# A change to a kernel

A Trainium2 kernel in Tile for eight cores. Each change is traced through the code before it is run; then its result is given, and at the end why.

## The inputs

From the reference program:

~~~python
kernel_name = 'mk_xattn_seq_d1_seqx_r4_8824ba'
~~~

The reference program's inputs, by name, type and shape, before any split over the cores:

~~~text
x: bfloat16 [8, 512, 320]
ctx_2048: bfloat16 [8, 64, 512]
fside_S_0: bfloat16 [512]
L0_xattn_W_q: bfloat16 [320, 320]
L0_xattn_W_k: bfloat16 [512, 320]
L0_xattn_W_v: bfloat16 [512, 320]
L0_xattn_W_k_ip: bfloat16 [512, 320]
L0_xattn_W_v_ip: bfloat16 [512, 320]
L0_xattn_W_out: bfloat16 [320, 320]
L0_xattn_b_out: bfloat16 [320]
~~~

## The kernel

This version passes the check below.

~~~python
import numpy as np
import ml_dtypes
from concourse import mybir
from concourse.masks import make_identity
from concourse.libnrt import PhysicalAddress, logical_to_physical_core_id
from concourse.kernels.custom_comms.operand import get_peer_info
ET = mybir.EngineType
AF = mybir.ActivationFunctionType
ALU = mybir.AluOpType
AX = mybir.AxisListType
BF = mybir.dt.bfloat16
F32 = mybir.dt.float32
H, DH, T, NIP = 20, 16, 60, 4
NPAIR = H // 2
C = 320
E = 512
NJ = 4
ORDER = """
xt0 fill xe0 ctT fill fill ctE1 fill ctE0 kp sqc q0 kbm G np qe0 xt1 xt3 rn gse xt2 xe1 rl sx00 g2 xe3 sx01 q1
vb2 mx00 xe2 q3 mx02 qe1 mx03 ipk mx01 qe3 sx10 kse sx11 mt0 kipm mx10 q2 mte0 mx12 ipv mx13 fmc qe2 st04 mx11
vse2 vipm sx20 mt1 ex00 V mx21 ex02 ex03 mx20 y00 mte1 y02 vse py00 st14 ex01 vb1 ys02 sx21 y01 ex10 mx22 wfm
py02 ex11 py01 y10 ex12 mx23 u0 ex13 py10 sx31 wfe mt2 ue0 y12 mx32 u1 mte2 mx33 ys12 sx30 st24 ue1 mx30 py12
y11 ex22 mx31 is0 n0a ex21 is1 n0b py11 mt3 sqP is3 ex20 y21 recP n1b mte3 n1a ex23 py21 y20 to1 is2 y22 wmP
py20 u2 wlP to0 ota1 py22 n2a sq2 ue2 fill ote1 ota0 f1P n2b rec2 ote0 fpa1 f2P to2 wm2 f3P wl2 st34 f4P f12
feP f22 fpa0 ex30 c1P ex32 f32 c2P ota2 ex33 y30 f42 ex31 c30 y32 py30 ote2 otb0 y31 fe2 py32 otbe0 fpa2 fpb0
py31 n3b u3 ose0 c31 n3a c12 sq3 otb1 fill c22 fill otbe1 fill wm3 rec3 fill wl3 c32 fpb1 to3 otb2 fill ose1
fill f13 ota3 otbe2 fill f23 fpb2 ote3 f33 fill f43 ose2 fpa3 fe3 fill c13 fill fill c23 fill fill fill c33
fill otb3 fill fill otbe3 fill fill fpb3 ose3
""".split()
PAIR = (0, 1)
Y_ON_POOL = {(0, 2), (1, 2)}
TEXT_ON_POOL = {0, 1, 2}
X_EVAC = 'VVAA'
RESIDUAL = 'PE'
def input_shard_spec():
    return {
        "x": (("core_a", "core_b", "hbm"), None, None),
        "ctx_2048": (("core_a", "core_b", "hbm"), None, None),
    }
def _consts():
    p = np.arange(128)
    mask8 = (p[:, None] // 16 == np.arange(8)[None, :]).astype(np.float32)
    maskA = ((p[:, None] // 16) % 2 == np.arange(2)[None, :]).astype(np.float32)
    maskV = ((p[:, None] // 64 == np.arange(2)[None, :]) & (p[:, None] % 64 < T)).astype(np.float32)
    maskG = ((p[:, None] // 64 == p[None, :] // 64) & (p[:, None] % 64 < T) & (p[None, :] % 64 < T)).astype(np.float32)
    sel = np.zeros((4, 32, 3, 2, 64), np.float32)
    for g in range(4):
        for c in range(3 if g < 2 else 2):
            for i in range(2):
                sel[g, c * 2 + i, c, i, :T] = 1.0
    return np.concatenate([mask8, maskA, maskV, maskG, sel.reshape(128, 384)], 1).astype(ml_dtypes.bfloat16)
def kernel(tc, ins, outs):
    nc = tc.nc
    out = outs[0]
    x, ctx, fs = ins["x"], ins["ctx_2048"], ins["fside_S_0"]
    Wq, Wk, Wv = ins["L0_xattn_W_q"], ins["L0_xattn_W_k"], ins["L0_xattn_W_v"]
    Wki, Wvi, Wo, bo = (ins["L0_xattn_W_k_ip"], ins["L0_xattn_W_v_ip"], ins["L0_xattn_W_out"], ins["L0_xattn_b_out"])
    c_d = nc.inline_tensor(_consts(), name="c_const")
    with (
        tc.sbuf_pool(name="cst", bufs=1) as cp,
        tc.sbuf_pool(name="wk", bufs=4) as wp,
        tc.psum_pool(name="ps", bufs=8) as pp,
    ):
        def ct(shape, name, dt=BF):
            return cp.tile(shape, dt, name=name)
        def bank(dt=F32, name="bank"):
            return pp.tile([128, 512 if dt == F32 else 1024], dt, name=name, tag="b")
        xs = [ct([128, 2, 384], f"xs{h}") for h in range(2)]
        cx = ct([128, E // 2], "cx")
        wq = ct([128, 3, 384], "wq")
        wk = ct([128, 4, 384], "wk_")
        wv = ct([128, 4, C], "wv")
        wki = ct([128, 4, 384], "wki")
        wvi = ct([128, 4, 384], "wvi")
        wo = ct([128, 2, C], "wo")
        wo2 = ct([128, C], "wo2")
        cst = ct([128, 524], "cst")
        idt = ct([128, 128], "idt")
        fmb = ct([128, NJ], "fmb")
        fm = ct([128, NJ], "fm", F32)
        ident = idt[:]
        mask8 = cst[:, 0:8]
        maskA = cst[:, 8:10]
        maskV = cst[:, 10:12]
        maskG = cst[:, 12:140]
        sel = cst[:, 140:524].rearrange("p (c m) -> p c m", c=3)
        with tc.manual_schedule(engines={ET.PE, ET.DVE, ET.Activation, ET.Pool, ET.SP}):
            xv = x[0].rearrange("(p j) c -> p j c", j=NJ)
            nc.sync.dma_start(out=xs[0][:, 0, 0:C], in_=xv[:, 0, :])
            nc.scalar.dma_start(out=cx[:], in_=ctx[0].rearrange("t (h e) -> h t e", h=2))
            nc.scalar.preload_act_table_set("natural_log_exp_and_others")
            nc.sync.dma_start(out=wk[:, :, 0:C], in_=Wk.rearrange("(k p) c -> p k c", p=128))
            nc.sync.dma_start(out=wq[:, 0:2, 0:C], in_=Wq[0:256, :].rearrange("(k p) c -> p k c", p=128))
            nc.sync.dma_start(out=wq[0:64, 2, 0:C], in_=Wq[256:320, :])
            nc.sync.dma_start(out=cst[:], in_=c_d[:, :])
            nc.vector.memset(ident, 0.0)
            make_identity(nc, ident, nomemset=True)
            nc.sync.dma_start(out=xs[0][:, 1, 0:C], in_=xv[:, 1, :])
            nc.sync.dma_start(out=xs[1][:, :, 0:C], in_=xv[:, 2:4, :])
            nc.sync.dma_start(out=wv[:], in_=Wv.rearrange("(k p) c -> p k c", p=128))
            nc.sync.dma_start(out=wki[:, :, 0:C], in_=Wki.rearrange("(k p) c -> p k c", p=128))
            nc.sync.dma_start(out=wvi[:, :, 0:C], in_=Wvi.rearrange("(k p) c -> p k c", p=128))
            nc.sync.dma_start(out=wo[:], in_=Wo[0:256, :].rearrange("(k p) c -> p k c", p=128))
            nc.sync.dma_start(out=wo2[0:64, :], in_=Wo[256:320, :])
            nc.sync.dma_start(out=fmb[:], in_=fs.rearrange("(p j) -> p j", j=NJ))
            warm = ct([128, 512], "warm")
            nc.vector.memset(warm[:], 0.0)
            wb = bank(name="wb")
            for _ in range(4):
                nc.tensor.matmul(wb[:], lhsT=warm[:, 0:128], rhs=warm[:], start=True, stop=True)
            for h in range(2):
                nc.vector.memset(xs[h][:, :, C:384], 0.0)
            nc.vector.memset(wq[:, :, C:384], 0.0)
            nc.vector.memset(wq[64:128, 2, :], 0.0)
            nc.vector.memset(wk[:, :, C:384], 0.0)
            m = ct([128, NJ, 128], "m")
            nc.vector.memset(m[:], 0.0)
            oxt = [ct([128, 384], f"oxt{j}") for j in range(NJ)]
            nc.gpsimd.memset(wki[:, :, C:384], 0.0)
            nc.gpsimd.memset(wvi[:, :, C:384], 0.0)
            nc.gpsimd.memset(wo2[64:128, :], 0.0)
            nc.gpsimd.dma_start(out=wo2[125:126, :], in_=bo[None, :])
            ones = ct([128, 128], "ones")
            nc.gpsimd.memset(ones[:], 1.0)
            for j in range(NJ):
                nc.vector.memset(oxt[j][:, 380:384], 0.0)
                nc.vector.memset(oxt[j][:, 381:382], 1.0)
            kb = ct([128, 3, 2, 64], "kb")
            nc.vector.memset(kb[:, :, :, T:64], 0.0)
            cT = ct([128, 4, 2, 64], "cT")
            xT = [ct([128, 3, 128], f"xT{j}") for j in range(NJ)]
            qT = [ct([128, 3, 128], f"qT{j}") for j in range(NJ)]
            gs = ct([128, 128], "gs", F32)
            sqc = ct([128, 4, 4], "sqc")
            g2 = ct([128, 128], "g2")
            rn = ct([128, 4], "rn", F32)
            rn2 = ct([128, 4], "rn2", F32)
            vs = ct([128, C], "vs")
            vb = ct([128, NPAIR, 2, 21], "vb")
            tn = ct([128, 2, 4], "tn", F32)
            rt = ct([128, 4], "rt", F32)
            kip = ct([128, 3, 8, 4], "kip")
            vz = ct([128, 520], "vz")
            dv = ct([128, 3, 3], "dv")
            nc.gpsimd.memset(vz[:], 0.0)
            ips = [ct([128, 12], f"ips{i}") for i in range(2)]
            rv = [ct([128, 8, C], f"rv{j}") for j in range(NJ)]
            B = {}
            ops = {}
            def flat(ap):
                return ap.rearrange("p a b -> p (a b)")
            WCH = [0, 2, 1, 3]
            def ctT():
                B["ct"] = bank(BF, "ctp")
                for k in range(2):
                    nc.tensor.transpose(B["ct"][:, k * 128:(k + 1) * 128], cx[:, k * 128:(k + 1) * 128], ident)
            ops["ctT"] = ctT
            ctv = lambda: B["ct"][:, 0:256].rearrange("p (k t) -> p k t", k=4)
            ops["ctE0"] = lambda: nc.vector.tensor_copy(cT[:, :, 0, :], ctv())
            ops["ctE1"] = lambda: nc.vector.tensor_copy(cT[:, :, 1, :], ctv())
            def kp():
                B["kp"] = bank(name="kp")
                for c in range(3):
                    for k in range(4):
                        nc.tensor.matmul(B["kp"][:, c * 64:c * 64 + T], lhsT=wk[:, WCH[k], c * 128:(c + 1) * 128], rhs=cT[:, k, 0, 0:T], start=(k == 0), stop=(k == 3))
            ops["kp"] = kp
            def kbm():
                nc.vector.tensor_tensor(
                    out=kb[:, :, :, 0:T],
                    in0=B["kp"][:, 0:192].rearrange("p (c t) -> p c t", c=3)[:, :, 0:T].unsqueeze(2).to_broadcast([128, 3, 2, T]),
                    in1=maskA.unsqueeze(1).unsqueeze(3).to_broadcast([128, 3, 2, T]),
                    op=ALU.mult)
            ops["kbm"] = kbm
            def gram():
                B["gp"] = bank(name="gp")
                for k in range(4):
                    nc.tensor.matmul(B["gp"][:, 0:128], lhsT=cT[:, k], rhs=cT[:, k], start=(k == 0), stop=(k == 3))
            ops["G"] = gram
            ops["gse"] = lambda: nc.scalar.copy(gs[:], B["gp"][:, 0:128])
            ops["g2"] = lambda: nc.gpsimd.tensor_tensor(out=g2[:], in0=gs[:], in1=maskG, op=ALU.mult)
            ops["sqc"] = lambda: nc.gpsimd.tensor_tensor(out=sqc[:], in0=cT[:, :, 0, T:64], in1=cT[:, :, 0, T:64], op=ALU.mult)
            def ipn():
                B["np"] = bank(name="np_")
                for k in range(4):
                    nc.tensor.matmul(B["np"][:, 0:4], lhsT=ones[:], rhs=sqc[:, k, :], start=(k == 0), stop=(k == 3))
            ops["np"] = ipn
            ops["rn"] = lambda: nc.vector.tensor_scalar(rn[:], B["np"][:, 0:4], 1e-24, 4.0, ALU.max, ALU.mult)
            def rl():
                nc.scalar.activation(rn[:], rn[:], AF.Ln)
                nc.scalar.activation(rn2[:], rn[:], AF.Exp, scale=-0.5)
            ops["rl"] = rl
            def vproj():
                B["vp"] = bank(name="vp")
                for k in range(4):
                    nc.tensor.matmul(B["vp"][:, 0:C], lhsT=cT[:, k], rhs=wv[:, WCH[k], :], start=(k == 0), stop=(k == 3))
            ops["V"] = vproj
            ops["vse"] = lambda: nc.scalar.copy(vs[:], B["vp"][:, 0:C])
            def vb1():
                nc.gpsimd.tensor_tensor(
                    out=vb[:, :, :, 0:DH],
                    in0=vs[:].rearrange("p (a i d) -> p a i d", a=NPAIR, i=2),
                    in1=maskV.unsqueeze(1).unsqueeze(3).to_broadcast([128, NPAIR, 2, DH]),
                    op=ALU.mult)
                nc.gpsimd.tensor_copy(vb[:, :, :, 16], maskV.unsqueeze(1).to_broadcast([128, NPAIR, 2]))
            ops["vb1"] = vb1
            def vb2():
                nc.gpsimd.tensor_tensor(out=rt[:], in0=gs[:, T:64], in1=rn2[:], op=ALU.mult)
                nc.gpsimd.tensor_tensor(
                    out=tn[:], in0=rt[:].unsqueeze(1).to_broadcast([128, 2, 4]),
                    in1=maskV.unsqueeze(2).to_broadcast([128, 2, 4]), op=ALU.mult)
                nc.gpsimd.tensor_copy(vb[:, :, :, 17:21], tn[:].unsqueeze(1).to_broadcast([128, NPAIR, 2, 4]))
            ops["vb2"] = vb2
            def ip_ops(w, dst, i, mm, ev, mk):
                def f():
                    B["ip", i] = bank(name="ip")
                    for c in range(3):
                        for k in range(4):
                            nc.tensor.matmul(B["ip", i][:, c * 4:(c + 1) * 4], lhsT=w[:, WCH[k], c * 128:(c + 1) * 128], rhs=cT[:, k, 0, T:64], start=(k == 0), stop=(k == 3))
                ops[mm] = f
                ops[ev] = lambda: nc.scalar.copy(ips[i][:], B["ip", i][:, 0:12])
                if dst is not None:
                    ops[mk] = lambda: nc.gpsimd.tensor_tensor(
                        out=dst[:],
                        in0=ips[i][:].rearrange("p (c n) -> p c n", c=3).unsqueeze(2).to_broadcast([128, 3, 8, 4]),
                        in1=mask8.unsqueeze(1).unsqueeze(3).to_broadcast([128, 3, 8, 4]),
                        op=ALU.mult)
            ip_ops(wki, kip, 0, "ipk", "kse", "kipm")
            ip_ops(wvi, None, 1, "ipv", "vse2", None)
            def vipm():
                vv = ips[1][:].rearrange("p (c n) -> p c n", c=3)
                nc.gpsimd.tensor_tensor(out=dv[:], in0=vv[:, :, 0:3], in1=vv[:, :, 3:4].to_broadcast([128, 3, 3]), op=ALU.subtract)
                nc.gpsimd.tensor_tensor(
                    out=vz[:, 64:520].rearrange("p (c r) -> p c r", c=3)[:, :, 0:24].rearrange("p c (h n) -> p c h n", n=3),
                    in0=dv[:].unsqueeze(2).to_broadcast([128, 3, 8, 3]),
                    in1=mask8.unsqueeze(1).unsqueeze(3).to_broadcast([128, 3, 8, 3]),
                    op=ALU.mult)
                nc.gpsimd.tensor_copy(vz[:, 0:384].rearrange("p (c m) -> p c m", m=128)[:, :, 124], vv[:, :, 3])
            ops["vipm"] = vipm
            def wfm():
                B["wf"] = bank(name="wfp")
                for c in range(3):
                    nc.tensor.matmul(B["wf"][:, 0:C], lhsT=vz[:, c * 128:(c + 1) * 128], rhs=wo[:, c, :] if c < 2 else wo2[:], start=(c == 0), stop=(c == 2))
            ops["wfm"] = wfm
            ops["wfe"] = lambda: nc.scalar.copy(wo2[64:125, :], B["wf"][64:125, 0:C])
            def fmc():
                nc.gpsimd.tensor_copy(fm[:], fmb[:])
                for j in range(NJ):
                    nc.gpsimd.tensor_copy(oxt[j][:, 380:381], fmb[:, j:j + 1])
            ops["fmc"] = fmc
            ops["fill"] = lambda: nc.tensor.matmul(bank(name="fill")[:, 0:256], lhsT=warm[:, 0:128], rhs=warm[:, 0:256], start=True, stop=True)
            def width(g):
                return 384 if g < 2 else 256
            def chunks(g):
                return range(3 if g < 2 else 2)
            def row_ops(j):
                def xt():
                    B["xt", j] = bank(BF, "xtp")
                    for c in range(3):
                        nc.tensor.transpose(B["xt", j][:, c * 128:(c + 1) * 128], xs[j // 2][:, j % 2, c * 128:(c + 1) * 128], ident)
                ops[f"xt{j}"] = xt
                def xe():
                    src = B["xt", j][:, 0:384]
                    if X_EVAC[j] == "V":
                        nc.vector.tensor_copy(flat(xT[j][:]), src)
                    else:
                        nc.scalar.copy(flat(xT[j][:]), src)
                ops[f"xe{j}"] = xe
                def q():
                    B["q", j] = bank(name="qp")
                    for c in range(3):
                        for k in range(3):
                            nc.tensor.matmul(B["q", j][:, c * 128:(c + 1) * 128], lhsT=wq[:, k, c * 128:(c + 1) * 128], rhs=xT[j][:, k, :], start=(k == 0), stop=(k == 2))
                ops[f"q{j}"] = q
                ops[f"qe{j}"] = lambda: nc.scalar.copy(flat(qT[j][:]), B["q", j][:, 0:384])
                def groups(p, c):
                    return [g for g in ((2 * p, 2 * p + 1) if p < 2 else range(4)) if c in chunks(g)]
                def sx(p):
                    def f():
                        for g in groups(p, 0):
                            B["sx", j, g] = bank(name="sx")
                        for c in range(3):
                            for g in groups(p, c):
                                rows = slice(32 * g, 32 * g + 32)
                                nc.tensor.matmul(B["sx", j, g][:, c * 128:(c + 1) * 128], lhsT=qT[j][rows, c, :], rhs=kb[rows, c],
                                                 start=True, stop=True, tile_position=(32 * g, 0))
                    return f
                def mx(g):
                    nh = 6 if g < 2 else 4
                    return lambda: nc.vector.tensor_reduce(
                        out=m[:, j, 32 * g:32 * g + nh],
                        in_=B["sx", j, g][:, 0:nh * 64].rearrange("p (h t) -> p h t", t=64)[:, :, 0:T],
                        axis=AX.X, op=ALU.max, negate=True)
                def mt():
                    mtp = B["mt", j] = bank(BF, "mtp")
                    nc.tensor.transpose(mtp[:, 0:128], m[:, j, :], ident)
                ops[f"mt{j}"] = mt
                def mte():
                    B["mT", j] = wp.tile([128, 128], BF, name="mT")
                    nc.scalar.copy(B["mT", j][:], B["mt", j][:, 0:128])
                ops[f"mte{j}"] = mte
                def st(p):
                    def f():
                        for g in groups(p, 0):
                            B["st", j, g] = bank(name="st")
                        for c in range(3):
                            for first in (True, False):
                                for g in groups(p, c):
                                    rows = slice(32 * g, 32 * g + 32)
                                    nc.tensor.matmul(B["st", j, g][:, c * 128:(c + 1) * 128], lhsT=sel[rows, c, :] if first else kb[rows, c],
                                                     rhs=B["mT", j][rows, :] if first else qT[j][rows, c, :],
                                                     start=first, stop=not first, tile_position=(32 * g, 0))
                    return f
                def gcol(g):
                    return (min(g, 2), 256 if g == 3 else 0)
                def part(kind, g):
                    t, o = gcol(g)
                    if (kind, j, t) not in B:
                        B[kind, j, t] = wp.tile([128, 512 if t == 2 else 384], BF, name=f"{kind}{t}")
                    return B[kind, j, t][:, o:o + width(g)]
                def ex(g):
                    return lambda: nc.scalar.activation(part("pt", g), B["st", j, g][:, 0:width(g)], AF.Exp, scale=0.25)
                def y(g):
                    def f():
                        B["y", j, g] = bank(name="yp")
                        n = 512 if g == 2 else 384
                        nc.tensor.matmul(B["y", j, g][:, 0:n], lhsT=g2[:], rhs=B["pt", j, g][:], start=True, stop=True)
                    return f
                def ys(g):
                    def f():
                        B["ys", j, g] = wp.tile([128, 512], BF, name="ys")
                        n = 512 if g == 2 else 384
                        nc.scalar.copy(B["ys", j, g][:, 0:n], B["y", j, g][:, 0:n])
                    return f
                def py(g):
                    def f():
                        part("py", g)
                        n = 512 if g == 2 else 384
                        if (j, g) in Y_ON_POOL:
                            nc.gpsimd.tensor_tensor(out=B["py", j, g][:], in0=B["ys", j, g][:, 0:n], in1=B["pt", j, g][:], op=ALU.mult)
                        else:
                            nc.vector.tensor_tensor(out=B["py", j, g][:], in0=B["y", j, g][:, 0:n], in1=B["pt", j, g][:], op=ALU.mult)
                    return f
                for p, tag in enumerate("014"):
                    ops[f"sx{j}{tag}"] = sx(p)
                    ops[f"st{j}{tag}"] = st(p)
                for g in range(4):
                    ops[f"mx{j}{g}"] = mx(g)
                    ops[f"ex{j}{g}"] = ex(g)
                    ops[f"y{j}{g}"] = y(g)
                    ops[f"ys{j}{g}"] = ys(g)
                    ops[f"py{j}{g}"] = py(g)
                def u():
                    B["u", j] = bank(name="u")
                    for g in range(4):
                        for c in chunks(g):
                            pr = 4 * c + g
                            nc.tensor.matmul(B["u", j][:, pr * 42:(pr + 1) * 42], lhsT=part("pt", g)[:, c * 128:(c + 1) * 128], rhs=vb[:, pr], start=True, stop=True)
                ops[f"u{j}"] = u
                def ibank():
                    if ("ib", j) not in B:
                        t = bank(name="ib")
                        if j in PAIR:
                            for i, k in enumerate(PAIR):
                                B["ib", k] = (t[:, H * i:H * i + H], t[:, 40 + 80 * i:120 + 80 * i])
                            B["ibP"] = (t[:, 0:40], t[:, 40:200])
                        else:
                            B["ib", j] = B[f"ib{j}"] = (t[:, 0:H], t[:, 20:100])
                    return B["ib", j]
                def n2(gs_):
                    def f():
                        for g in gs_:
                            for c in chunks(g):
                                pr = 4 * c + g
                                nc.tensor.matmul(ibank()[0][:, 2 * pr:2 * pr + 2], lhsT=part("py", g)[:, c * 128:(c + 1) * 128], rhs=maskV, start=True, stop=True)
                    return f
                ops[f"n{j}a"] = n2((0, 1))
                ops[f"n{j}b"] = n2((2, 3))
                def ipsc():
                    for c in range(3):
                        nn = 32 if c < 2 else 16
                        nc.tensor.matmul(ibank()[1][:, 32 * c:32 * c + nn], lhsT=qT[j][:, c, :], rhs=flat(kip[:, c])[:, 0:nn], start=True, stop=True)
                ops[f"is{j}"] = ipsc
                oT = wp.tile([128, 3, 128], BF, name="oT")
                if j in PAIR:
                    i_ = PAIR.index(j)
                    ops[f"ue{j}"] = lambda: nc.scalar.copy(usP[:, 420 * i_:420 * (i_ + 1)], B["u", j][:, 0:420])
                elif j in TEXT_ON_POOL:
                    B[f"us{j}"] = wp.tile([128, H, DH], F32, name="us")
                    ops[f"ue{j}"] = lambda: nc.scalar.copy(B[f"us{j}"][:], B["u", j][:, 0:420].rearrange("p (h e) -> p h e", e=21)[:, :, 0:DH])
                def to():
                    dst = oxt[j][:, 0:C].rearrange("p (h d) -> p h d", d=DH)
                    if j in PAIR:
                        sl = slice(H * PAIR.index(j), H * PAIR.index(j) + H)
                        src, rr = usP[:].rearrange("p (h e) -> p h e", e=21)[:, sl, 0:DH], B["recP"][:, sl]
                    else:
                        src = B[f"us{j}"][:] if j in TEXT_ON_POOL else B["u", j][:, 0:420].rearrange("p (h e) -> p h e", e=21)[:, :, 0:DH]
                        rr = B[f"rec{j}"][:]
                    eng = nc.gpsimd if j in TEXT_ON_POOL else nc.vector
                    eng.tensor_tensor(out=dst, in0=src, in1=rr.unsqueeze(2).to_broadcast([128, H, DH]), op=ALU.mult)
                ops[f"to{j}"] = to
                def ota():
                    B["ota", j] = bank(BF, "ota")
                    for k in range(2):
                        nc.tensor.transpose(B["ota", j][:, k * 128:(k + 1) * 128], oxt[j][:, k * 128:(k + 1) * 128], ident)
                ops[f"ota{j}"] = ota
                ops[f"ote{j}"] = lambda: nc.scalar.copy(flat(oT[:, 0:2]), B["ota", j][:, 0:256])
                def fpa():
                    B["fp", j] = bank(name="fp")
                    for k in range(2):
                        nc.tensor.matmul(B["fp", j][:, 0:C], lhsT=oT[:, k, :], rhs=wo[:, k, :], start=(k == 0), stop=False)
                    for c in range(3 if RESIDUAL == "PE" else 0):
                        w_ = 128 if c < 2 else 64
                        nc.tensor.matmul(B["fp", j][:, c * 128:c * 128 + w_], lhsT=xT[j][:, c, :], rhs=ident[:, 0:w_], start=False, stop=False)
                ops[f"fpa{j}"] = fpa
                def otb():
                    B["otb", j] = bank(BF, "otb")
                    nc.tensor.transpose(B["otb", j][:, 0:128], oxt[j][:, 256:384], ident)
                ops[f"otb{j}"] = otb
                ops[f"otbe{j}"] = lambda: nc.scalar.copy(oT[:, 2], B["otb", j][:, 0:128])
                ops[f"fpb{j}"] = lambda: nc.tensor.matmul(B["fp", j][:, 0:C], lhsT=oT[:, 2, :], rhs=wo2[:], start=False, stop=True)
                def ose():
                    if RESIDUAL == "PE":
                        nc.scalar.copy(rv[j][:, 0, :], B["fp", j][:, 0:C])
                    else:
                        nc.vector.tensor_tensor(out=rv[j][:, 0, :], in0=B["fp", j][:, 0:C], in1=xs[j // 2][:, j % 2, 0:C], op=ALU.add)
                ops[f"ose{j}"] = ose
            def ip_softmax(s, js):
                hh = H * len(js)
                w0 = wp.tile([128, hh], F32, name="w0" + s)
                w1 = wp.tile([128, hh], F32, name="w1" + s)
                rec = B["rec" + s] = wp.tile([128, hh], F32, name="rec" + s)
                f_ = wp.tile([128, hh, NIP], F32, name="f" + s)
                mx_ = wp.tile([128, hh], F32, name="mx" + s)
                e_ = wp.tile([128, hh, NIP], F32, name="e" + s)
                se = wp.tile([128, hh], F32, name="se" + s)
                def b4(t):
                    return t[:].unsqueeze(2).to_broadcast([128, hh, NIP])
                def uv():
                    t = usP[:] if s == "P" else B["u", js[0]][:, 0:420]
                    return t.rearrange("p (h e) -> p h e", e=21)
                ops["sq" + s] = lambda: nc.scalar.activation(w0[:], uv()[:, :, 16], AF.Square, scale=1e-12)
                ops["wm" + s] = lambda: nc.vector.tensor_tensor(out=w0[:], in0=B["ib" + s][0], in1=w0[:], op=ALU.max)
                def wl():
                    nc.scalar.activation(w1[:], w0[:], AF.Ln)
                    nc.scalar.activation(w1[:], w1[:], AF.Exp, scale=-0.5)
                ops["wl" + s] = wl
                ops["rec" + s] = lambda: nc.vector.reciprocal(rec[:], uv()[:, :, 16])
                ops["f1" + s] = lambda: nc.vector.tensor_tensor(out=f_[:], in0=uv()[:, :, 17:21], in1=b4(w1), op=ALU.mult)
                ops["f2" + s] = lambda: nc.vector.scalar_tensor_tensor(
                    out=flat(f_[:]), in0=B["ib" + s][1], scalar=0.25, in1=flat(f_[:]), op0=ALU.mult, op1=ALU.add)
                ops["f3" + s] = lambda: nc.vector.tensor_reduce(out=mx_[:], in_=f_[:], axis=AX.X, op=ALU.max)
                ops["f4" + s] = lambda: nc.vector.tensor_tensor(out=f_[:], in0=f_[:], in1=b4(mx_), op=ALU.subtract)
                ops["fe" + s] = lambda: nc.scalar.activation(e_[:], f_[:], AF.Exp)
                ops["c1" + s] = lambda: nc.vector.tensor_reduce(out=se[:], in_=e_[:], axis=AX.X, op=ALU.add)
                ops["c2" + s] = lambda: nc.vector.reciprocal(se[:], se[:])
                def c3(i, j):
                    return lambda: nc.vector.scalar_tensor_tensor(
                        out=oxt[j][:, C:C + 60].rearrange("p (h n) -> p h n", n=3), in0=e_[:, H * i:H * i + H, 0:3], scalar=fm[:, j:j + 1],
                        in1=se[:, H * i:H * i + H].unsqueeze(2).to_broadcast([128, H, 3]), op0=ALU.mult, op1=ALU.mult)
                for i, j in enumerate(js):
                    ops[f"c3{j}"] = c3(i, j)
            usP = ct([128, 840], "usP", F32)
            for j in range(NJ):
                row_ops(j)
                if j not in PAIR:
                    ip_softmax(str(j), (j,))
            ip_softmax("P", PAIR)
            seq = sorted(range(NJ), key=lambda j: ORDER.index(f"ose{j}"))
            oall = out.rearrange("b (p j) c -> p b j c", j=NJ)
            for name in ORDER:
                ops[name]()
                if name in (f"ose{seq[0]}", f"ose{seq[1]}"):
                    j = int(name[3])
                    nc.sync.dma_start(out=oall[:, 0, j, :], in_=rv[j][:, 0, :])
            nc.scalar.dma_start(out=oall[:, 0, seq[-1], :], in_=rv[seq[-1]][:, 0, :])
        slots = [rv[j][:, 1:8, :] for j in range(NJ)]
        with tc.collective(replica_groups=[list(range(8))], shared_outs=slots, sems=NJ) as cc:
            for arm in tc.SwitchCoreId([ET.Pool, ET.SP], n=128):
                r = arm.logical % 8
                dst = arm.logical - r
                core = lambda q: PhysicalAddress.from_phys(logical_to_physical_core_id(dst + q))
                info = get_peer_info(arm.pa, core(0))
                if r != 0:
                    for i, j in enumerate(seq):
                        cc.remote_dma(rv[j][:, r, :], rv[j][:, 0, :], remote_sem=cc.sems[i],
                                      pid=info.peer_pid, routing_id=info.peer_routing_id,
                                      dma_engine_mask=info.peer_dma_mask)
                else:
                    cc.wait_entry_barrier(synchronizes=slots)
                    tot = sum(get_peer_info(core(q), core(0)).peer_dma_mask.bit_count() for q in range(1, 8))
                    for i, j in enumerate(seq):
                        own = i != NJ - 2
                        cc.wait_inc(cc.sems[i], tot, acquire=[slots[j]])
                        nc.sync.dma_start(out=oall[:, int(own):8, j, :], in_=rv[j][:, int(own):8, :])
~~~

## The check

Each version is built for the chip and then run in the instruction-level simulator with its race detector on. The run must end, and the outputs must be finite and agree with the reference within bounds. A version can fail by a data race, a semaphore race, a deadlock, NaN or inf, wrong values, a read of memory that it has not written, or a refusal by the build. The simulator fills memory that was never written with NaN and refuses most reads of bytes that still belong to an earlier tile. Tile gives a tile its slot at its first write; tiles of one tag take their slots in the order in which the code first writes them, while other ready work may be reordered; a deadlock over slots is found when the kernel is built.

## Change 1, to the kernel above

~~~diff
--- before.py
+++ after.py
@@ -28,6 +28,8 @@
 fill otb3 fill fill otbe3 fill fill fpb3 ose3
 """.split()
 PAIR = (0, 1)
+C3_ON_POOL = (0, 1, 2)
+F4_ON_POOL = ('P',)
 Y_ON_POOL = {(0, 2), (1, 2)}
 TEXT_ON_POOL = {0, 1, 2}
 X_EVAC = 'VVAA'
@@ -449,12 +451,12 @@
                 ops["f2" + s] = lambda: nc.vector.scalar_tensor_tensor(
                     out=flat(f_[:]), in0=B["ib" + s][1], scalar=0.25, in1=flat(f_[:]), op0=ALU.mult, op1=ALU.add)
                 ops["f3" + s] = lambda: nc.vector.tensor_reduce(out=mx_[:], in_=f_[:], axis=AX.X, op=ALU.max)
-                ops["f4" + s] = lambda: nc.vector.tensor_tensor(out=f_[:], in0=f_[:], in1=b4(mx_), op=ALU.subtract)
+                ops["f4" + s] = lambda: (nc.gpsimd if s in F4_ON_POOL else nc.vector).tensor_tensor(out=f_[:], in0=f_[:], in1=b4(mx_), op=ALU.subtract)
                 ops["fe" + s] = lambda: nc.scalar.activation(e_[:], f_[:], AF.Exp)
                 ops["c1" + s] = lambda: nc.vector.tensor_reduce(out=se[:], in_=e_[:], axis=AX.X, op=ALU.add)
                 ops["c2" + s] = lambda: nc.vector.reciprocal(se[:], se[:])
                 def c3(i, j):
-                    return lambda: nc.vector.scalar_tensor_tensor(
+                    return lambda: (nc.gpsimd if j in C3_ON_POOL else nc.vector).scalar_tensor_tensor(
                         out=oxt[j][:, C:C + 60].rearrange("p (h n) -> p h n", n=3), in0=e_[:, H * i:H * i + H, 0:3], scalar=fm[:, j:j + 1],
                         in1=se[:, H * i:H * i + H].unsqueeze(2).to_broadcast([128, H, 3]), op0=ALU.mult, op1=ALU.mult)
                 for i, j in enumerate(js):
~~~

### Trace

1. Hunk one adds two constants, `C3_ON_POOL = (0, 1, 2)` and `F4_ON_POOL = ('P',)`. Hunk two changes `f4` for s = "P" from the Vector queue to Pool: in place on `f_` [128, 40, 4] F32, reading `mx_` [128, 40] F32. It also changes `c3` for j = 0, 1, 2 to `nc.gpsimd.scalar_tensor_tensor`: it writes `oxt[j][:, 320:380]` BF16 and reads `e_` F32, `fm[:, j:j+1]` F32 and `se` F32. ORDER, banks, tags, semaphores and shapes are unaltered.

2. Memory legality. The Trainium skill, on PSUM, states that GpSimd cannot touch PSUM. `f_`, `mx_`, `e_`, `se` come from `wp.tile`, `fm` and `oxt` from `ct`, and both `wp` and `cp` are `sbuf_pool`. Within `ip_softmax` the PSUM operands `B["ib" + s]` and `B["u", ...]` sit in `sq`, which stays on Activation, and in `wm`, `f1`, `f2`, `rec`, which stay on Vector. No moved instruction has a PSUM operand.

3. Instruction legality of `f4P`. It is a `tensor_tensor` with `ALU.subtract`, with a zero-step last dim on in1. The passing code issues on Pool `dv[:] ... op=ALU.subtract` with `vv[:, :, 3:4].to_broadcast([128, 3, 3])`, which is the same op with the same kind of broadcast, though in BF16. F32 operands on Pool appear in `to` and in `rt`. Shapes: out 40 x 4, in0 40 x 4, in1 40 x 4. In place with identical addresses per element, each element is read before it is written. This operand set is of a form Pool already takes.

4. Instruction legality of `c3`. Question: does Pool take `scalar_tensor_tensor` with a [P,1] pointer scalar? Existing Pool compute instructions here are `tensor_tensor`, `tensor_copy`, `memset` and the identity builder. No printed Pool line has `scalar_tensor_tensor`. The Trainium skill's GPSIMD page lists custom and elementwise work, and names `tensor_tensor`, `memset`, `tensor_copy`, `iota`; it does not say whether this instruction exists for the engine. It names the port-mux floor for two-input operations, which concerns speed. What decides is the builder's opcode check, which is not printed. The method is called on an engine object; a missing method or an engine assertion would stop the build in the first `c3`, `c30`. This remains an open risk, with no printed line establishing a refusal.

5. Shapes of `c3`, i = 0, j = 0: out `oxt[0][:, 320:380]` viewed (20, 3); in0 `e_[:, 0:20, 0:3]`; in1 `se[:, 0:20]` broadcast (20, 3); scalar `fm[:, 0:1]`. For j = 1, i = 1: `e_[:, 20:40, 0:3]`. For j = 2, i = 0 in its own softmax "2" tiles. All start at partition 0, so no quadrant mismatch.

6. Program order of producers. In ORDER: `f1P`, `f2P`, `f3P`, then `f4P`, `feP`, `c1P`, `c2P`, `c30`, `c31`. `f4P` reads `f_` written by `f2P` on Vector and `mx_` by `f3P`; `feP` on Activation reads Pool's result. `fm` is written by `fmc` on Pool long before. For row 2: `c12 ... c22 ... c32 ... otb2`. Every write precedes its read.

7. Synchronisation. `manual_schedule(engines=...)` names Pool among the engines, fixing queue order. Question: are semaphores still generated? The kernel has no explicit wait there, and `ys02` on Activation to `py02` on Pool already crosses engines unaided. Dependencies are followed per tile, so Vector-to-Pool and Pool-to-Activation edges are drawn. `c30` to `otb0` is Pool to TensorE, like `to0` to `ota0`.

8. Same-engine hazard. The Trainium skill warns that consecutive Pool instructions do not synchronise Q7 cores. `c3` reads partition p and writes partition p, so no core reads another core's partitions. `to0` writes `oxt[0][:, 0:320]`, `c30` columns 320 to 380, `fmc` 380: disjoint.

9. Deadlock by queue order. Pool order now runs `to0, to1, f4P, c30, to2, c31, c32`, per ORDER: `to0 ... to1`, `f4P`, `c30`, `c31`, `to2`, `c32`, correcting the first listing: `to2` stands before `f4P`, after `f2P` and `wm2`? ORDER reads `f1P n2b rec2 ote0 fpa1 f2P to2 wm2 f3P wl2 st34 f4P`; so `to2`, `f4P`, `c30`, `c31`, `c32`. `to2` needs `rec2` and `ue2`, both earlier. All waits point backwards in one total order, so no cycle. Slots: every `wp` tag keeps its first writer order, since `f4` and `c3` first-write no tile.

10. Values: arithmetic is the same (e · fm · 1/se) with rounding to BF16 at the output.

11. Forecast: dataflow, order and bounds all close. The riskiest new access is Pool's pointer-scalar `scalar_tensor_tensor` in `c30`; its inputs are closed by `fmc` and `c2P`, its opcode support remains unproved. A pass is likelier than a build refusal.

Verdict before the run: it passes the check (chance of passing: 66 in 100).

### Result

The version was refused by the build.

~~~text
ValueError: I-771: Engine Pool is invalid for TensorScalarPtr instruction. Must be DVE. A scalar_tensor_tensor runs only on the Vector engine (DVE), and the compiler refuses the program. Use nc.vector.scalar_tensor_tensor
~~~

## Trying a fix

The message refuses a TensorScalarPtr instruction on engine Pool and says that scalar_tensor_tensor runs only on DVE. Only hunk two's `c3` line issues one there: for j in `C3_ON_POOL = (0, 1, 2)` it picks `nc.gpsimd`, so `c30`, `c31` and `c32` are all illegal. Step 4 left this question open. `f4P` is a `tensor_tensor`, and `f2` keeps its `nc.vector.scalar_tensor_tensor`, so neither is touched by the message. A repair that keeps `c3` on Pool must form e · fm · (1/sum) there with instructions it takes. Two `tensor_tensor` multiplies do so: `se` by the broadcast `fm` column, then `e_` by that product. Moving `c3` back to Vector would also build, but would undo half of the change; j = 3 stays there as before.

~~~diff
--- before.py
+++ after.py
@@ -457,5 +457,13 @@
                 ops["c2" + s] = lambda: nc.vector.reciprocal(se[:], se[:])
                 def c3(i, j):
-                    return lambda: (nc.gpsimd if j in C3_ON_POOL else nc.vector).scalar_tensor_tensor(
+                    if j in C3_ON_POOL:
+                        def f():
+                            sl = se[:, H * i:H * i + H]
+                            nc.gpsimd.tensor_tensor(out=sl, in0=sl, in1=fm[:, j:j + 1].to_broadcast([128, H]), op=ALU.mult)
+                            nc.gpsimd.tensor_tensor(
+                                out=oxt[j][:, C:C + 60].rearrange("p (h n) -> p h n", n=3), in0=e_[:, H * i:H * i + H, 0:3],
+                                in1=sl.unsqueeze(2).to_broadcast([128, H, 3]), op=ALU.mult)
+                        return f
+                    return lambda: nc.vector.scalar_tensor_tensor(
                         out=oxt[j][:, C:C + 60].rearrange("p (h n) -> p h n", n=3), in0=e_[:, H * i:H * i + H, 0:3], scalar=fm[:, j:j + 1],
                         in1=se[:, H * i:H * i + H].unsqueeze(2).to_broadcast([128, H, 3]), op0=ALU.mult, op1=ALU.mult)
~~~

No `scalar_tensor_tensor` remains on Pool. The new operands are all in SBUF, of shapes [128, 20] and [128, 20, 3]. `c30` and `c31` scale disjoint halves of the pair's `se`, `c32` its own tile, and nothing reads `se` afterwards. Each Q7 core rereads only its own partitions. No tile or bank is added, and only F32 rounding can shift. The small remaining risk is a second refusal, hidden by the first. Chance of passing: 91 in 100.

The patched version passed the check.

The run confirms that the program builds and stays within the check's bounds with `c30`, `c31` and `c32` as pairs of Pool `tensor_tensor` multiplies; it was not run on a chip. The patch cures the fault and keeps both moves to Pool. It gives up the fused form: Pool takes three more instructions, and each of the three rows now overwrites its columns of `se`. No run tested the `f4P` move alone. No other printed place needs mending.

## Why change 1 failed

The deciding rule comes from the build's message: this fused instruction belongs to the Vector engine alone, whatever memory its operands lie in. Before the change these lines were protected because `c3` was issued on `nc.vector` for every row, as `f2` still is. The message names no `ORDER` entry; `c30` is likely, being the first of the three in `ORDER`.

On a chip. The build refuses this version, so no program exists and nothing reaches a chip.

The trace in hindsight. Step 4 put the right question and noted that no printed Pool line uses `scalar_tensor_tensor`. It then left the point as "an open risk", and step 11 still called a pass likelier. It was assumed without support that an elementwise op legal on Vector may be moved to Pool. The kernel before the change gave a strong hint: there every `scalar_tensor_tensor` (`f2`, `c3`) is on `nc.vector`, while Pool's arithmetic is all `tensor_tensor`, even where `vb2` needs a chain of two multiplies. A hint is not the rule, which the engine's real instruction support supplies.

Step 9 first listed `f4P, c30` before `to2`, then corrected itself. It also listed `to0` before `to1` and never corrected that: `ORDER` has `to1` first. The slip has no part in the refusal. Step 10's claim of unchanged arithmetic never came into play; the patched version does regroup the product, and it stayed within the bounds. The runs showed no second fault.

To carry over. When a change moves an instruction from Vector to Pool, check that Pool accepts that exact instruction, not only its memory and shapes: `scalar_tensor_tensor` is refused on Pool, while a plain `tensor_tensor` multiply or subtract builds there.
